# A change to a kernel

A Trainium2 kernel in Tile. Each change is traced through the code before it is run; then its result is given, and at the end why.

## The inputs

From the reference program:

~~~python
kernel_name = 'mk_hybrid_d2_jaxref_r8_948e2f'
~~~

The reference program's inputs, by name, type and shape:

~~~text
L0_attn_a_x: float32 [2, 1024, 128]
L0_attn_a_query_proj: float32 [16, 64, 128]
L0_attn_a_key_proj: float32 [128, 64]
L0_attn_a_value_proj: float32 [128, 64]
L0_attn_a_output_proj: float32 [128, 16, 64]
L0_attn_b_w_q: float32 [16, 64, 128]
L0_attn_b_w_k: float32 [16, 64, 128]
L0_attn_b_w_v: float32 [16, 64, 128]
L0_attn_b_w_o: float32 [128, 1024]
L0_ffn_weight: float32 [128, 128]
L0_ffn_bias: float32 [128]
L1_attn_a_Wq: float32 [128, 16, 64]
L1_attn_a_Wkv_down: float32 [128, 32]
L1_attn_a_Wk_up: float32 [32, 16, 64]
L1_attn_a_Wv_up: float32 [32, 16, 64]
L1_attn_a_Wout: float32 [16, 64, 128]
L1_attn_b_Q_w: float32 [16, 128, 64]
L1_attn_b_Q_b: float32 [16, 64]
L1_attn_b_K_w: float32 [16, 128, 64]
L1_attn_b_K_b: float32 [16, 64]
L1_attn_b_V_w: float32 [16, 128, 64]
L1_attn_b_V_b: float32 [16, 64]
L1_attn_b_O_w: float32 [16, 64, 128]
L1_attn_b_O_b: float32 [128]
L1_ffn_router: float32 [128, 8]
L1_ffn_experts_gate: float32 [8, 128, 64]
L1_ffn_experts_up: float32 [8, 128, 64]
L1_ffn_experts_down: float32 [8, 64, 128]
L1_ffn_shared_gate: float32 [128, 128]
L1_ffn_shared_up: float32 [128, 128]
L1_ffn_shared_down: float32 [128, 128]
~~~

## The kernel

This version passes the check below. Lines that stand in the diff are not repeated here, as marked.

~~~python
from collections import deque
from contextlib import ExitStack
import concourse.bass as bass
import concourse.tile as tile
from concourse import mybir
from concourse.masks import make_identity
from concourse._compat import with_exitstack
F32 = mybir.dt.float32
BF16 = mybir.dt.bfloat16
I32 = mybir.dt.int32
AF = mybir.ActivationFunctionType
ALU = mybir.AluOpType
AX = mybir.AxisListType
PSUM = bass.MemoryType.PSUM
P = 128
B, S, D = 2, 1024, 128
NT = S // P
H, DH = 16, 64
NPAIR = H // 2
QB = 512
NQB = S // QB
TPB = QB // P
AB = 256
NAB = S // AB
TPA = AB // P
NE, DE = 8, 64
LD = 32
MXB = 32
NEG = -float(2.0**100)
SCALE = 1.0 / 8.0
LAG = 2
@with_exitstack
def kernel_body(ctx: ExitStack, tc: tile.TileContext, a: dict, out: bass.AP):
    nc = tc.nc
# ... lines 35 to 48 stand in the diff
    for b in range(B):
        xb = xpool.tile([P, NT, D], F32, tag=f"x{b}", name=f"x{b}")
        for g in range(NT // TPB):
            nc.sync.dma_start(
                out=xb[:, g * TPB : (g + 1) * TPB, :],
                in_=a["x"][b, g * QB : (g + 1) * QB, :].rearrange("(t p) d -> p t d", p=P),
            )
        x_sb.append(xb)
    def load_attn(names):
        w = {}
        for key, src in names.items():
            ap = a[src]
            if key == "wo":
                t = wpool.tile([P, NPAIR, D], F32, tag="wo", name=f"wo_{src}")
                nc.sync.dma_start(out=t, in_=ap.rearrange("(c p) d -> p c d", p=P))
            elif key == "wk2":
                t = wpool.tile([D, 2, DH], F32, tag=key, name=f"{key}_{src}")
                for h in range(2):
                    nc.sync.dma_start(out=t[:, h, :], in_=ap)
            else:
                t = wpool.tile(list(ap.shape), F32, tag=key, name=f"{key}_{src}")
                nc.sync.dma_start(out=t, in_=ap)
            w[key] = t
        return w
    w_names = [
        {"wk2": "l0a_wk", "wv1": "l0a_wv", "wq": "l0a_wq"},
        {"wq": "l0b_wq", "wk": "l0b_wk", "wv": "l0b_wv"},
        {"wq": "l1a_wq", "wk": "l1a_wk", "wv": "l1a_wv"},
        {"wq": "l1b_wq", "wk": "l1b_wk", "wv": "l1b_wv"},
    ]
    wo_names = ["l0a_wo", "l0b_wo", "l1a_wo", "l1b_wo"]
    weights = {0: load_attn(w_names[0])}
    wo = {0: load_attn({"wo": wo_names[0]})["wo"]}
    ident = const.tile([P, P], F32, tag="ident", name="ident")
    make_identity(nc, ident)
    unit_f = work.tile([P, 2, P], F32, tag="f512", name="unit_f", bufs=6)
    over_f = work.tile([P, 2, P], F32, tag="f512", name="over_f", bufs=6)
    nc.gpsimd.memset(unit_f, 0.0)
    nc.gpsimd.memset(over_f, 0.0)
    for r in (slice(0, DH), slice(DH, P)):
        for f in range(2):
            nc.gpsimd.affine_select(
                out=unit_f[r, f, :], in_=unit_f[r, f, :], pattern=[[-1, P]],
                compare_op=ALU.not_equal, fill=1.0, base=f * DH, channel_multiplier=1,
            )
            nc.gpsimd.affine_select(
                out=over_f[r, f, :], in_=over_f[r, f, :], pattern=[[-1, P]],
                compare_op=ALU.is_ge, fill=NEG, base=f * DH, channel_multiplier=1,
            )
    unit = const.tile([P, 2, P], BF16, tag="unit", name="unit")
    over = const.tile([P, 2, P], BF16, tag="over", name="over")
    nc.vector.tensor_copy(unit, unit_f)
    nc.vector.tensor_copy(over, over_f)
    sel = const.tile([NE, NE // 2, 2, DE], F32, tag="sel", name="sel")
    nc.gpsimd.memset(sel, 1.0)
    nc.gpsimd.affine_select(
        out=sel, in_=sel, pattern=[[-2, NE // 2], [-1, 2], [0, DE]], compare_op=ALU.is_equal,
        fill=0.0, base=0, channel_multiplier=1,
    )
    lower = const.tile([P, NE, NE], F32, tag="lower", name="lower")
    nc.gpsimd.memset(lower, 1.0)
    nc.gpsimd.affine_select(
        out=lower, in_=lower, pattern=[[1, NE], [-1, NE]], compare_op=ALU.is_gt,
        fill=0.0, base=0, channel_multiplier=0,
    )
    def load_const(name, shape, src, eng=nc.gpsimd):
        t = const.tile(shape, F32, tag=name, name=name)
        eng.dma_start(out=t, in_=src)
        return t
    ffn_w = load_const("ffn_w", [P, D], a["ffn_w"])
    ffn_bias = load_const("ffn_bias", [P, D], a["ffn_b"].partition_broadcast(P))
# ... lines 120 to 126 stand in the diff
    m_up = load_const("m_up", [D, NE * DE], a["m_up"])
    m_down = load_const("m_down", [P, NE // 2, D], a["m_down"].rearrange("(c p) d -> p c d", p=P))
    m_sgate = load_const("m_sgate", [D, P], a["m_sgate"])
    m_sup = load_const("m_sup", [D, P], a["m_sup"])
    m_sdown = load_const("m_sdown", [P, D], a["m_sdown"])
    def layernorm(xt, nm):
        st = small.tile([P, TPB, nc.vector.BN_STATS_DIM], F32, tag="bst", name=f"bst_{nm}")
        mv = small.tile([P, TPB, 2], F32, tag="bmv", name=f"bmv_{nm}")
        for t in range(TPB):
            nc.vector.bn_stats(out=st[:, t, :], in_=xt[:, t, :])
            nc.vector.bn_aggr(out=mv[:, t, :], in_=st[:, t, :])
        va = small.tile([P, TPB], F32, tag="lnva", name=f"lnva_{nm}")
        y = small.tile([P, TPB], F32, tag="lny", name=f"lny_{nm}")
        t2 = small.tile([P, TPB], F32, tag="lnt", name=f"lnt_{nm}")
        nc.vector.tensor_scalar(out=va, in0=mv[:, :, 1], scalar1=1e-5, scalar2=None, op0=ALU.add)
        nc.vector.tensor_scalar(
            out=t2.bitcast(I32), in0=va.bitcast(I32), scalar1=1, scalar2=None,
            op0=ALU.arith_shift_right,
        )
        nc.vector.tensor_scalar(
            out=y.bitcast(I32), in0=t2.bitcast(I32), scalar1=-1.0, scalar2=float(0x5F3759DF),
            op0=ALU.mult, op1=ALU.add,
        )
        for _ in range(3):
            nc.gpsimd.tensor_tensor(out=t2, in0=y, in1=y, op=ALU.mult)
            nc.gpsimd.tensor_tensor(out=t2, in0=t2, in1=va, op=ALU.mult)
            nc.gpsimd.tensor_scalar(
# ... lines 154 to 166 stand in the diff
            nc.tensor.transpose(pt[:, t * P : (t + 1) * P], xn[:, t, :], ident)
        nc.scalar.copy(xT, pt)
    def group(b, g):
        return x_sb[b][:, g * TPB : (g + 1) * TPB, :]
    def mx_round(src, n, nm):
        nb = n // MXB
        blk = src.rearrange("p (c k) -> p c k", k=MXB)
        sc = small.tile([P, QB // MXB], F32, tag="mxs", name=f"mxs_{nm}")
        rs = small.tile([P, QB // MXB], F32, tag="mxr", name=f"mxr_{nm}")
        nc.vector.tensor_reduce(
            out=sc[:, :nb], in_=blk, axis=AX.X, op=ALU.max, apply_absolute_value=True
        )
        nc.vector.tensor_scalar(
            out=sc[:, :nb], in0=sc[:, :nb], scalar1=1.0 / 7.5, scalar2=1e-30,
            op0=ALU.mult, op1=ALU.max,
        )
        nc.vector.reciprocal(out=rs[:, :nb], in_=sc[:, :nb])
        def tmp(k):
            return work.tile([P, QB], F32, tag="f512", name=f"mx{k}_{nm}", bufs=6)[:, :n]
        y, m, t, r = tmp("y"), tmp("m"), tmp("t"), tmp("r")
        nc.vector.tensor_tensor(
            out=y.rearrange("p (c k) -> p c k", k=MXB), in0=blk,
            in1=rs[:, :nb].unsqueeze(2).to_broadcast([P, nb, MXB]), op=ALU.mult,
        )
        nc.vector.tensor_scalar(
# ... lines 192 to 199 stand in the diff
        yield None
        nc.vector.tensor_tensor(out=t, in0=r, in1=y, op=ALU.subtract)
        nc.vector.scalar_tensor_tensor(out=t, in0=t, scalar=16.0, in1=m, op0=ALU.mult, op1=ALU.is_ge)
        yield None
        nc.vector.scalar_tensor_tensor(out=t, in0=t, scalar=0.125, in1=m, op0=ALU.mult, op1=ALU.mult)
        nc.vector.tensor_tensor(out=r, in0=r, in1=t, op=ALU.subtract)
        nc.vector.tensor_tensor(
            out=y.rearrange("p (c k) -> p c k", k=MXB), in0=r.rearrange("p (c k) -> p c k", k=MXB),
            in1=sc[:, :nb].unsqueeze(2).to_broadcast([P, nb, MXB]), op=ALU.mult,
        )
        yield y
    ffn_wT = const.tile([P, D], F32, tag="ffn_wT", name="ffn_wT")
    def quantize_weight():
        for wd in mx_round(ffn_w, D, "w"):
            if wd is None:
                yield
        pw = ps_m.tile([P, QB], F32, tag="pm", name="pw")
        nc.tensor.transpose(pw[:, :D], wd, ident)
        nc.scalar.copy(ffn_wT, pw[:, :D])
        yield
# ... lines 220 to 233 stand in the diff
                po[:, t, :], lhsT=xT[:, t * P : (t + 1) * P], rhs=ffn_wT, start=True, stop=True
            )
        o = work.tile([P, TPB, D], F32, tag="t512", name=f"fo_{k}")
        nc.vector.tensor_tensor(
# ... lines 238 to 252 stand in the diff
                pr[:, t, :], lhsT=xT[:, t * P : (t + 1) * P], rhs=m_router, start=True, stop=True
            )
        mx = small.tile([P, TPB], F32, tag="rmx", name=f"rmx_{k}")
        nc.vector.tensor_reduce(out=mx, in_=pr, axis=AX.X, op=ALU.max)
        pb = small.tile([P, TPB, NE], F32, tag="rpb", name=f"rpb_{k}")
        nc.vector.tensor_tensor(
# ... lines 259 to 271 stand in the diff
        eq = work.tile([P, TPB, NE, NE], F32, tag="req", name=f"req_{k}", bufs=1)
        nc.vector.tensor_tensor(out=gt, in0=pj, in1=pe, op=ALU.is_gt)
        nc.vector.tensor_tensor(out=eq, in0=pj, in1=pe, op=ALU.is_equal)
# ... lines 275 to 281 stand in the diff
        coef = small.tile([P, TPB, NE], F32, tag="rcf", name=f"rcf_{k}")
        nc.vector.scalar_tensor_tensor(
            out=coef, in0=rank, scalar=1.5, in1=pb, op0=ALU.is_lt, op1=ALU.mult
        )
# ... lines 286 to 294 stand in the diff
            wu = m_up[:, c * P : (c + 1) * P] if c < NE // 2 else m_sup
            gg = ps_m.tile([P, QB], F32, tag="pm", name=f"gg_{k}_{c}")
            nc.tensor.matmul(gg, lhsT=wg, rhs=xT, start=True, stop=True)
            sg = work.tile([P, QB], F32, tag="t512", name=f"sg_{k}_{c}")
            nc.scalar.activation(sg, gg, AF.Tanh, scale=0.5)
# ... lines 300 to 306 stand in the diff
            nc.vector.scalar_tensor_tensor(
                out=hc, in0=sg, scalar=0.5, in1=uu, op0=ALU.mult, op1=ALU.mult
            )
            hid.append(hc)
            if c < NE // 2:
                cb = ps_m.tile([P, QB], F32, tag="pm", name=f"cb_{k}_{c}")
                nc.tensor.matmul(
                    cb, lhsT=sel[:, c].rearrange("e h d -> e (h d)"), rhs=coefT,
# ... lines 315 to 321 stand in the diff
                nc.tensor.matmul(
                    po[:, t, :], lhsT=hid[c][:, t * P : (t + 1) * P],
                    rhs=m_down[:, c, :] if c < NE // 2 else m_sdown,
# ... lines 325 to 337 stand in the diff
        dict(nm="c", causal=True, kind="latent", ffn=moe_group, fnm="m"),
        dict(nm="d", causal=True, kind="bias", ffn=moe_group, fnm="n"),
    ]
    xTs, kvs, attnT, qT, kT, vs = {}, {}, {}, {}, {}, {}
# ... lines 342 to 351 stand in the diff
        if L["kind"] == "latent":
            lT = work.tile([LD, S], F32, tag="latT", name=f"latT_{k}", bufs=2)
            for hf in range(NQB):
                pl = ps_m.tile([LD, QB], F32, tag="pm", name=f"pl_{k}_{hf}")
                cols = slice(hf * QB, (hf + 1) * QB)
                nc.tensor.matmul(pl, lhsT=wkvd, rhs=xT[:, cols], start=True, stop=True)
                nc.scalar.copy(lT[:, cols], pl)
                yield
            kvs[li, b] = lT
        if L["kind"] == "shared":
            kk = qkp.tile([P, S], F32, tag="k", name=f"k_{k}")
            for hf in range(NQB):
                pk = ps_m.tile([P, QB], F32, tag="pm", name=f"pk_{k}_{hf}")
                cols = slice(hf * QB, (hf + 1) * QB)
                nc.tensor.matmul(
                    pk, lhsT=w["wk2"].rearrange("p h d -> p (h d)"), rhs=xT[:, cols],
                    start=True, stop=True,
                )
                nc.scalar.copy(kk[:, cols], pk)
                yield
            v = qkp.tile([P, NT, 2, DH], F32, tag="v", name=f"v_{k}")
            pv = ps_m.tile([P, NT, DH], F32, tag="pm", name=f"pv_{k}")
            for t in range(NT):
                nc.tensor.matmul(
                    pv[:, t, :], lhsT=xT[:, t * P : (t + 1) * P], rhs=w["wv1"],
                    start=True, stop=True,
                )
            nc.scalar.copy(v[:, :, 0, :], pv)
            nc.vector.tensor_copy(v[:, :, 1, :], pv)
            yield
            for p in range(NPAIR):
                kT[li, b, p], vs[li, b, p] = kk, v
    def project(u):
        li, b, p = u
        L, w = layers[li], weights[li]
        k = f"{L['nm']}{b * NPAIR + p}"
        hd = slice(p * P, (p + 1) * P)
        q = qT[u] = qkp.tile([P, S], F32, tag="q", name=f"q_{k}")
        for hf in range(NQB):
            cols = slice(hf * QB, (hf + 1) * QB)
            pp = ps_m.tile([P, QB], F32, tag="pm", name=f"pq_{k}_{hf}")
            nc.tensor.matmul(
                pp, lhsT=w["wq"][:, hd], rhs=xTs[li, b][:, cols], start=True, stop=True
            )
            if L["kind"] == "bias":
                nc.vector.tensor_scalar(
                    out=q[:, cols], in0=pp, scalar1=b_q[:, p : p + 1], scalar2=SCALE,
                    op0=ALU.add, op1=ALU.mult,
                )
            else:
                nc.vector.tensor_scalar(
                    out=q[:, cols], in0=pp, scalar1=SCALE, scalar2=None, op0=ALU.mult
                )
            yield
        if L["kind"] == "shared":
            return
        kk = kT[u] = qkp.tile([P, S], F32, tag="k", name=f"k_{k}")
        for hf in range(NQB):
            cols = slice(hf * QB, (hf + 1) * QB)
            pp = ps_m.tile([P, QB], F32, tag="pm", name=f"pk_{k}_{hf}")
            nc.tensor.matmul(
                pp, lhsT=w["wk"][:, hd], rhs=kvs[li, b][:, cols], start=True, stop=True
            )
            if L["kind"] == "bias":
                nc.scalar.activation(kk[:, cols], pp, AF.Identity, bias=b_k[:, p : p + 1])
            else:
                nc.scalar.copy(kk[:, cols], pp)
            yield
        v = vs[u] = qkp.tile([P, NT, 2, DH], F32, tag="v", name=f"v_{k}")
        for hf in range(NQB):
            pv = ps_m.tile([P, TPB, P], F32, tag="pm", name=f"pv_{k}_{hf}")
            for t in range(TPB):
                kt = hf * TPB + t
                nc.tensor.matmul(
                    pv[:, t, :], lhsT=kvs[li, b][:, kt * P : (kt + 1) * P], rhs=w["wv"][:, hd],
# ... lines 427 to 437 stand in the diff
            yield
# ... lines 439 to 576 stand in the diff
        for g in range(NQB):
            yield from finish_group(li, b, g)
        finished.add((li, b))
        if b == B - 1 and li < 3:
            wo[li + 1] = load_attn({"wo": wo_names[li + 1]})["wo"]
        for g in range(NQB):
            yield from L["ffn"](L["fnm"], b, g, li == 3)
        if li < 3:
            yield from start_batch(li + 1, b)
# ... lines 586 to 621 stand in the diff
                for part in parts:
                    drain(part)
                parts = []
                if n + 1 < len(units):
                    nu = units[n + 1]
                    if nu[:2] != u[:2]:
                        if nu[0] not in weights:
                            weights[nu[0]] = load_attn(w_names[nu[0]])
                        while nu[:2] not in xTs:
# ... lines 631 to 658 stand in the diff
        "x": i["L0_attn_a_x"],
        "l0a_wq": i["L0_attn_a_query_proj"].transpose(2, 0, 1).reshape(dm, H * DH),
        "l0a_wk": i["L0_attn_a_key_proj"],
        "l0a_wv": i["L0_attn_a_value_proj"],
        "l0a_wo": i["L0_attn_a_output_proj"].transpose(1, 2, 0).reshape(H * DH, dm),
        "l0b_wq": i["L0_attn_b_w_q"].transpose(2, 0, 1).reshape(dm, H * DH),
        "l0b_wk": i["L0_attn_b_w_k"].transpose(2, 0, 1).reshape(dm, H * DH),
        "l0b_wv": i["L0_attn_b_w_v"].transpose(2, 0, 1).reshape(dm, H * DH),
        "l0b_wo": i["L0_attn_b_w_o"].transpose(1, 0),
        "ffn_w": i["L0_ffn_weight"],
        "ffn_b": i["L0_ffn_bias"],
        "l1a_wq": i["L1_attn_a_Wq"].reshape(dm, H * DH),
        "l1a_wkvd": i["L1_attn_a_Wkv_down"],
        "l1a_wk": i["L1_attn_a_Wk_up"].reshape(LD, H * DH),
        "l1a_wv": i["L1_attn_a_Wv_up"].reshape(LD, H * DH),
        "l1a_wo": i["L1_attn_a_Wout"].reshape(H * DH, dm),
        "l1b_wq": i["L1_attn_b_Q_w"].transpose(1, 0, 2).reshape(dm, H * DH),
        "l1b_wk": i["L1_attn_b_K_w"].transpose(1, 0, 2).reshape(dm, H * DH),
        "l1b_wv": i["L1_attn_b_V_w"].transpose(1, 0, 2).reshape(dm, H * DH),
# ... lines 678 to 684 stand in the diff
        "m_up": i["L1_ffn_experts_up"].transpose(1, 0, 2).reshape(dm, NE * DE),
        "m_down": i["L1_ffn_experts_down"].reshape(NE * DE, dm),
        "m_sgate": i["L1_ffn_shared_gate"],
        "m_sup": i["L1_ffn_shared_up"],
        "m_sdown": i["L1_ffn_shared_down"],
    }
def kernel(**inputs):
    import numpy as _np
    import concourse.bacc as _bacc
    import concourse.tile as _tile
    from concourse import mybir as _mybir
    from concourse.bass_utils import run_bass_kernel_spmd as _run
    nc = _bacc.Bacc("TRN2", target_bir_lowering=False, num_devices=1)
    arrays, aps = {}, {}
    for name, v in _layouts({n: _np.asarray(v) for n, v in inputs.items()}).items():
        v = _np.ascontiguousarray(v)
        arrays[f"in_{name}"] = v
        aps[name] = nc.dram_tensor(
            f"in_{name}", v.shape, _mybir.dt.from_np(v.dtype), kind="ExternalInput"
        ).ap()
    out = nc.dram_tensor("out_0", (B, S, D), _mybir.dt.float32, kind="ExternalOutput").ap()
    with _tile.TileContext(nc) as tc:
        kernel_body(tc, aps, out)
    r = _run(nc, [arrays], core_ids=[0])
    return r.results[0]["out_0"]
~~~

## The check

Each version is built for the chip and then run in the instruction-level simulator with its race detector on. The run must end, and the outputs must be finite and agree with the reference within bounds. A version can fail by a data race, a semaphore race, a deadlock, NaN or inf, wrong values, a read of memory that it has not written, or a refusal by the build. The simulator fills memory that was never written with NaN and refuses most reads of bytes that still belong to an earlier tile. Tile gives a tile its slot at its first write; tiles of one tag take their slots in the order in which the code first writes them, while other ready work may be reordered; a deadlock over slots is found when the kernel is built.

## Change 1, to the kernel above

~~~diff
--- before.py
+++ after.py
@@ -35,14 +35,14 @@
     const = ctx.enter_context(tc.tile_pool(name="const", bufs=1))
     wpool = ctx.enter_context(tc.tile_pool(name="attn_w", bufs=1))
     xpool = ctx.enter_context(tc.tile_pool(name="x", bufs=1))
-    lnp = ctx.enter_context(tc.tile_pool(name="ln", bufs=2))
+    lnp = ctx.enter_context(tc.tile_pool(name="ln", bufs=1))
     work = ctx.enter_context(tc.tile_pool(name="work", bufs=2))
     small = ctx.enter_context(tc.tile_pool(name="small", bufs=4))
     qkp = ctx.enter_context(tc.tile_pool(name="qk", bufs=2))
     attp = ctx.enter_context(tc.tile_pool(name="att", bufs=1))
     probp = ctx.enter_context(tc.tile_pool(name="prob", bufs=LAG + 1))
-    probTp = ctx.enter_context(tc.tile_pool(name="probT", bufs=4))
-    ps_s = ctx.enter_context(tc.tile_pool(name="ps_s", bufs=2, space=PSUM))
+    probTp = ctx.enter_context(tc.tile_pool(name="probT", bufs=1))
+    ps_s = ctx.enter_context(tc.tile_pool(name="ps_s", bufs=1, space=PSUM))
     ps_av = ctx.enter_context(tc.tile_pool(name="ps_av", bufs=1, space=PSUM))
     ps_m = ctx.enter_context(tc.tile_pool(name="ps_m", bufs=3, space=PSUM))
     x_sb = []
@@ -120,7 +120,7 @@
     wkvd = load_const("wkvd", [D, LD], a["l1a_wkvd"])
     b_q = load_const("b_q", [P, NPAIR], a["l1b_bq"])
     b_k = load_const("b_k", [P, NPAIR], a["l1b_bk"])
-    b_v = load_const("b_v", [P, H * DH], a["l1b_bv"].partition_broadcast(P))
+    b_v = load_const("b_v", [P, NPAIR], a["l1b_bv"])
     b_o = load_const("b_o", [P, D], a["l1b_bo"].partition_broadcast(P))
     m_router = load_const("m_router", [D, NE], a["m_router"])
     m_gate = load_const("m_gate", [D, NE * DE], a["m_gate"])
@@ -154,13 +154,14 @@
                 out=t2, in0=t2, scalar1=-0.5, scalar2=1.5, op0=ALU.mult, op1=ALU.add
             )
             nc.gpsimd.tensor_tensor(out=y, in0=y, in1=t2, op=ALU.mult)
+        yield None
         xn = lnp.tile([P, TPB, D], F32, tag="xn", name=f"xn_{nm}")
         for t in range(TPB):
             nc.vector.tensor_scalar(
                 out=xn[:, t, :], in0=xt[:, t, :], scalar1=mv[:, t, 0:1], scalar2=y[:, t : t + 1],
                 op0=ALU.subtract, op1=ALU.mult,
             )
-        return xn
+        yield xn
     def transpose_into(xT, xn, nm):
         pt = ps_m.tile([P, QB], F32, tag="pm", name=f"pt_{nm}")
         for t in range(TPB):
@@ -192,8 +193,8 @@
             out=m.bitcast(I32), in0=y.bitcast(I32), scalar1=0x7F800000, scalar2=None,
             op0=ALU.bitwise_and,
         )
+        yield None
         nc.vector.tensor_scalar(out=m, in0=m, scalar1=1.0, scalar2=None, op0=ALU.max)
-        yield None
         big = 1.5 * 2.0**20
         nc.vector.scalar_tensor_tensor(out=t, in0=m, scalar=big, in1=y, op0=ALU.mult, op1=ALU.add)
         nc.vector.scalar_tensor_tensor(out=r, in0=m, scalar=-big, in1=t, op0=ALU.mult, op1=ALU.add)
@@ -220,14 +221,15 @@
     def dense_group(nm, b, g, last):
         k = f"{nm}{b}{g}"
         xt = group(b, g)
-        xn = layernorm(xt, k)
-        yield
+        for xn in layernorm(xt, k):
+            yield 0.7
         for xd in mx_round(xn.rearrange("p t d -> p (t d)"), QB, k):
             if xd is None:
-                yield
+                yield 0.7
+        yield 0.7
         xT = lnp.tile([P, QB], F32, tag="xTf", name=f"xT_{k}")
         transpose_into(xT, xd.rearrange("p (t d) -> p t d", d=D), k)
-        yield
+        yield 0.7
         po = ps_m.tile([P, TPB, D], F32, tag="pm", name=f"po_{k}")
         for t in range(TPB):
             nc.tensor.matmul(
@@ -238,15 +240,15 @@
             out=o, in0=po, in1=ffn_bias.unsqueeze(1).to_broadcast([P, TPB, D]), op=ALU.add
         )
         nc.gpsimd.tensor_tensor(out=xt, in0=xt, in1=o, op=ALU.add)
-        yield
+        yield 0.7
     def moe_group(nm, b, g, last):
         k = f"{nm}{b}{g}"
         xt = group(b, g)
         xT = lnp.tile([P, QB], F32, tag="xTf", name=f"xT_{k}")
-        xn = layernorm(xt, k)
-        yield
+        for xn in layernorm(xt, k):
+            yield 0.6
         transpose_into(xT, xn, k)
-        yield
+        yield 0.6
         pr = ps_m.tile([P, TPB, NE], F32, tag="pm", name=f"pr_{k}")
         for t in range(TPB):
             nc.tensor.matmul(
@@ -259,13 +261,14 @@
             out=pb, in0=pr, in1=mx.unsqueeze(2).to_broadcast([P, TPB, NE]), op=ALU.subtract
         )
         nc.scalar.activation(pb, pb, AF.Exp)
+        yield 0.6
         sm = small.tile([P, TPB], F32, tag="rsm", name=f"rsm_{k}")
         nc.vector.tensor_reduce(out=sm, in_=pb, axis=AX.X, op=ALU.add)
         nc.vector.reciprocal(out=sm, in_=sm)
         nc.vector.tensor_tensor(
             out=pb, in0=pb, in1=sm.unsqueeze(2).to_broadcast([P, TPB, NE]), op=ALU.mult
         )
-        yield
+        yield 0.6
         pe = pb.unsqueeze(3).to_broadcast([P, TPB, NE, NE])
         pj = pb.unsqueeze(2).to_broadcast([P, TPB, NE, NE])
         gt = work.tile([P, TPB, NE, NE], F32, tag="rgt", name=f"rgt_{k}", bufs=1)
@@ -275,7 +278,7 @@
         nc.vector.tensor_tensor(
             out=eq, in0=eq, in1=lower.unsqueeze(1).to_broadcast([P, TPB, NE, NE]), op=ALU.mult
         )
-        yield
+        yield 0.6
         nc.vector.tensor_tensor(out=gt, in0=gt, in1=eq, op=ALU.add)
         rank = small.tile([P, TPB, NE], F32, tag="rrk", name=f"rrk_{k}")
         nc.vector.tensor_reduce(out=rank, in_=gt, axis=AX.X, op=ALU.add)
@@ -286,9 +289,9 @@
         pc = ps_m.tile([NE, QB], F32, tag="pm", name=f"pc_{k}")
         for t in range(TPB):
             nc.tensor.transpose(pc[:, t * P : (t + 1) * P], coef[:, t, :], ident)
-        coefT = work.tile([NE, QB], F32, tag="cfT", name=f"cfT_{k}")
+        coefT = work.tile([NE, QB], F32, tag="cfT", name=f"cfT_{k}", bufs=1)
         nc.scalar.copy(coefT, pc)
-        yield
+        yield 0.6
         hid = []
         for c in range(NE // 2 + 1):
             wg = m_gate[:, c * P : (c + 1) * P] if c < NE // 2 else m_sgate
@@ -300,7 +303,7 @@
             nc.vector.scalar_tensor_tensor(
                 out=sg, in0=sg, scalar=1.0, in1=gg, op0=ALU.add, op1=ALU.mult
             )
-            yield
+            yield 0.6
             uu = ps_m.tile([P, QB], F32, tag="pm", name=f"uu_{k}_{c}")
             nc.tensor.matmul(uu, lhsT=wu, rhs=xT, start=True, stop=True)
             hc = work.tile([P, QB], F32, tag="f512", name=f"hid_{k}_{c}", bufs=6)
@@ -315,7 +318,7 @@
                     start=True, stop=True,
                 )
                 nc.vector.tensor_tensor(out=hc, in0=hc, in1=cb, op=ALU.mult)
-            yield
+            yield 0.6
         po = ps_m.tile([P, TPB, D], F32, tag="pm", name=f"po_{k}")
         for t in range(TPB):
             for c in range(NE // 2 + 1):
@@ -325,13 +328,13 @@
                     start=(c == 0), stop=(c == NE // 2),
                 )
             if t % 2:
-                yield
+                yield 0.6
         nc.vector.tensor_tensor(out=xt, in0=xt, in1=po, op=ALU.add)
         if last:
             nc.sync.dma_start(
                 out=out[b, g * QB : (g + 1) * QB, :].rearrange("(t p) d -> p t d", p=P), in_=xt
             )
-        yield
+        yield 0.6
     layers = [
         dict(nm="a", causal=False, kind="shared", ffn=dense_group, fnm="f"),
         dict(nm="b", causal=True, kind="full", ffn=dense_group, fnm="g"),
@@ -342,10 +345,10 @@
     def start_batch(li, b):
         L, w = layers[li], weights.get(li)
         k = f"{L['nm']}{b}"
-        xT = lnp.tile([P, S], F32, tag="xT", name=f"xT_{k}")
+        xT = lnp.tile([P, S], F32, tag="xT", name=f"xT_{k}", bufs=2)
         for g in range(NQB):
-            xn = layernorm(group(b, g), f"{k}_{g}")
-            yield
+            for xn in layernorm(group(b, g), f"{k}_{g}"):
+                yield
             transpose_into(xT[:, g * QB : (g + 1) * QB], xn, f"{k}_{g}")
             yield
         xTs[li, b] = kvs[li, b] = xT
@@ -427,11 +430,7 @@
                     start=True, stop=True,
                 )
             o = v[:, hf * TPB : (hf + 1) * TPB].rearrange("p t h d -> p t (h d)")
-            if L["kind"] == "bias":
-                nc.vector.tensor_tensor(
-                    out=o, in0=pv, in1=b_v[:, hd].unsqueeze(1).to_broadcast([P, TPB, P]), op=ALU.add
-                )
-            elif hf == 0:
+            if hf == 0:
                 nc.scalar.copy(o, pv)
             else:
                 nc.vector.tensor_copy(o, pv)
@@ -439,138 +438,148 @@
     def tag_of(u):
         li, b, p = u
         return f"{layers[li]['nm']}{b * NPAIR + p}"
-    probT = {}
+    ROWS = [slice(h * DH, (h + 1) * DH) for h in range(2)]
+    FULL_STEPS = [[qt] for qt in range(NT)]
+    CAUSAL_STEPS = [[7], [6, 0], [5, 1], [4, 2], [3]]
+    FULL_BANKS = [[0, 1], [2, 3]]
+    CAUSAL_BANKS = [[0, 3], [1, 2]]
+    probT, pv_of = {}, {}
+    def keys(u, qt):
+        return qt + 1 if layers[u[0]]["causal"] else NT
     def scores(u, qts):
         causal = layers[u[0]]["causal"]
         k = f"{tag_of(u)}_{qts[0]}"
         q, kk = qT[u], kT[u]
-        sc = [
-            ps_s.tile([P, 2 * QB], F32, tag="sc", name=f"sc_{k}_{h}") for h in range(2)
-        ]
-        rows = [slice(h * DH, (h + 1) * DH) for h in range(2)]
-        at = {}
+        sc = ps_s.tile([P, 2, 2 * QB], F32, tag="sc", name=f"sc_{k}")
+        at, o = {}, 0
         for qt in qts:
-            at[qt] = o = {1: P, 3: QB}.get(qt, 0) if causal else 0
-            nk = (qt + 1) * P if causal else S
+            at[qt] = o
+            nk = keys(u, qt) * P
             for c0 in range(0, nk, QB):
                 c1 = min(c0 + QB, nk)
                 diag = causal and c1 == nk
-                for h, r in enumerate(rows):
+                for h, r in enumerate(ROWS):
                     nc.tensor.matmul(
-                        sc[h][:, o + c0 : o + c1], lhsT=q[r, qt * P : (qt + 1) * P],
+                        sc[:, h, o + c0 : o + c1], lhsT=q[r, qt * P : (qt + 1) * P],
                         rhs=kk[r, c0:c1], start=True, stop=not diag,
                     )
                 if diag:
                     d = o + nk - P
-                    for h, r in enumerate(rows):
+                    for h, r in enumerate(ROWS):
                         nc.tensor.matmul(
-                            sc[h][:, d : d + P], lhsT=unit[r, 0, :], rhs=over[r, 0, :],
+                            sc[:, h, d : d + P], lhsT=unit[r, 0, :], rhs=over[r, 0, :],
                             start=False, stop=False,
                         )
-                    for h, r in enumerate(rows):
+                    for h, r in enumerate(ROWS):
                         nc.tensor.matmul(
-                            sc[h][:, d + DH : d + P], lhsT=unit[r, 1, :], rhs=over[r, 1, DH:],
+                            sc[:, h, d + DH : d + P], lhsT=unit[r, 1, :], rhs=over[r, 1, DH:],
                             start=False, stop=True,
                         )
-        nq = len(qts)
-        nmax = small.tile([P, 2, nq], F32, tag="nmax", name=f"nmax_{k}")
-        tot = small.tile([P, 2, nq], F32, tag="tot", name=f"tot_{k}")
-        pr = probp.tile([P, 2, S], F32, tag="pr", name=f"pr_{k}")
-        for h in range(2):
-            for n, qt in enumerate(qts):
-                nk = (qt + 1) * P if causal else S
+            o += nk
+        nmax = small.tile([P, len(qts), 2], F32, tag="nmax", name=f"nmax_{k}")
+        for n, qt in enumerate(qts):
+            c = slice(at[qt], at[qt] + keys(u, qt) * P)
+            for hs in [slice(0, 2)] if n else [slice(0, 1), slice(1, 2)]:
                 nc.vector.tensor_reduce(
-                    out=nmax[:, h, n : n + 1], in_=sc[h][:, at[qt] : at[qt] + nk], axis=AX.X,
-                    op=ALU.max, negate=True,
-                )
-        for h in range(2):
-            for n, qt in enumerate(qts):
-                nk = (qt + 1) * P if causal else S
-                c = slice(at[qt], at[qt] + nk)
+                    out=nmax[:, n, hs], in_=sc[:, hs, c], axis=AX.X, op=ALU.max, negate=True
+                )
+        return dict(u=u, qts=qts, at=at, sc=sc, nmax=nmax, k=k)
+    def exponentials(st):
+        u, k = st["u"], st["k"]
+        tot = st["tot"] = small.tile([P, len(st["qts"]), 2], F32, tag="tot", name=f"tot_{k}")
+        pr = st["pr"] = probp.tile([P, 2, S], F32, tag="pr", name=f"pr_{k}")
+        for n, qt in enumerate(st["qts"]):
+            c = slice(st["at"][qt], st["at"][qt] + keys(u, qt) * P)
+            for h in range(2):
                 nc.scalar.activation(
-                    pr[:, h, c], sc[h][:, c], AF.Exp, bias=nmax[:, h, n : n + 1],
-                    accum_out=tot[:, h, n : n + 1],
-                )
-        return dict(u=u, qts=qts, at=at, pr=pr, tot=tot, k=k)
+                    pr[:, h, c], st["sc"][:, h, c], AF.Exp, bias=st["nmax"][:, n, h : h + 1],
+                    accum_out=tot[:, n, h : h + 1],
+                )
     def normalize(st):
-        causal = layers[st["u"][0]]["causal"]
-        pr, tot, k = st["pr"], st["tot"], st["k"]
-        rec = small.tile([P, 2, len(st["qts"])], F32, tag="rec", name=f"rec_{k}")
-        nc.vector.reciprocal(out=rec, in_=tot)
-        for h in range(2):
-            for n, qt in enumerate(st["qts"]):
-                nk = (qt + 1) * P if causal else S
-                c = slice(st["at"][qt], st["at"][qt] + nk)
+        u, pr, k = st["u"], st["pr"], st["k"]
+        rec = small.tile([P, len(st["qts"]), 2], F32, tag="rec", name=f"rec_{k}")
+        nc.vector.reciprocal(out=rec, in_=st["tot"])
+        for n, qt in enumerate(st["qts"]):
+            c = slice(st["at"][qt], st["at"][qt] + keys(u, qt) * P)
+            for h in range(2):
                 nc.gpsimd.tensor_scalar(
-                    out=pr[:, h, c], in0=pr[:, h, c], scalar1=rec[:, h, n : n + 1], scalar2=1.0,
+                    out=pr[:, h, c], in0=pr[:, h, c], scalar1=rec[:, n, h : h + 1], scalar2=1.0,
                     op0=ALU.mult, op1=ALU.mult,
                 )
     def transposes(st):
         u, pr = st["u"], st["pr"]
         causal = layers[u[0]]["causal"]
-        parts = []
+        parts = [
+            (qt, k0, min(k0 + 2, keys(u, qt)))
+            for qt in st["qts"] for k0 in range(0, keys(u, qt), 2)
+        ]
+        st["parts"], st["first"] = len(parts), (len(parts) + 1) // 2
+        yield
+        for n, (qt, k0, k1) in enumerate(parts):
+            qb, cols = qt // TPA, slice(qt % TPA * P, (qt % TPA + 1) * P)
+            if (u, qb) not in probT:
+                nk = (qb + 1) * TPA if causal else NT
+                full = nk > NT // 2 + 1
+                probT[u, qb] = probTp.tile(
+                    [P, 2, NT if full else nk, AB], F32, tag="prT" if full else f"prT{nk}",
+                    name=f"prT_{tag_of(u)}_{qb}", bufs=2 if full else 1,
+                )
+            pt = ps_m.tile([P, 2, 2, P], F32, tag="pm", name=f"pp_{tag_of(u)}_{qt}_{k0}")
+            for h in range(2):
+                for kt in range(k0, k1):
+                    c0 = st["at"][qt] + kt * P
+                    nc.tensor.transpose(pt[:, h, kt - k0, :], pr[:, h, c0 : c0 + P], ident)
+            o, i = probT[u, qb][:, :, k0:k1, cols], pt[:, :, : k1 - k0, :]
+            if n < st["first"]:
+                nc.scalar.copy(o, i)
+            else:
+                nc.vector.tensor_copy(o, i)
+            yield
+    def weigh(u, qb, bank, kt):
+        li, b, p = u
+        L = layers[li]
+        nkt = keys(u, (qb + 1) * TPA - 1)
+        order = sorted(bank, key=lambda x: done_order[L["causal"]].index(x))
+        if qb == order[0] and kt == 0:
+            pv_of[u] = ps_av.tile([P, 2, AB], F32, tag="av", name=f"av_{tag_of(u)}_{qb}")
+        av, n = pv_of[u], bank.index(qb)
+        c0 = max(0, kt - qb * TPA) * P if L["causal"] else 0
         for h in range(2):
-            for qt in st["qts"]:
-                nkt = qt + 1 if causal else NT
-                parts += [(h, qt, k0, min(k0 + TPB, nkt)) for k0 in range(0, nkt, TPB)]
-        for n, (h, qt, k0, k1) in enumerate(parts):
-            qb, cols = qt // TPA, slice(qt % TPA * P, (qt % TPA + 1) * P)
-            key = (u, h, qb)
-            if key not in probT:
-                probT[key] = probTp.tile(
-                    [P, NT, AB], F32, tag="prT", name=f"prT_{tag_of(u)}_{h}_{qb}"
-                )
-            pt = ps_m.tile([P, TPB, P], F32, tag="pm", name=f"pp_{tag_of(u)}_{h}_{qt}_{k0}")
-            for kt in range(k0, k1):
-                c0 = st["at"][qt] + kt * P
-                nc.tensor.transpose(pt[:, kt - k0, :], pr[:, h, c0 : c0 + P], ident)
-            if n < len(parts) / 2:
-                nc.scalar.copy(probT[key][:, k0:k1, cols], pt[:, : k1 - k0, :])
+            nc.tensor.matmul(
+                av[h * DH : (h + 1) * DH, n, c0:], lhsT=vs[u][:, kt, h, :],
+                rhs=probT[u, qb][:, h, kt, c0:], start=(kt == 0), stop=(kt == nkt - 1),
+            )
+        if qb == order[1] and kt == nkt - 1:
+            if u not in attnT:
+                before = (li, b - 1) if b else (li - 1, B - 1)
+                while before[0] >= 0 and before not in finished:
+                    some(side, 1)
+                attnT[u] = attp.tile([P, NAB, AB], F32, tag=f"at{p}", name=f"attnT_{tag_of(u)}")
+            o = attnT[u][:, bank[0] : bank[1] + 1 : bank[1] - bank[0], :]
+            if L["kind"] == "bias":
+                nc.scalar.activation(o, av, AF.Identity, bias=b_v[:, p : p + 1])
             else:
-                nc.vector.tensor_copy(probT[key][:, k0:k1, cols], pt[:, : k1 - k0, :])
-            yield
-    def weigh(u, qb):
-        li, b, p = u
-        causal = layers[li]["causal"]
-        v = vs[u]
-        k = f"{tag_of(u)}_{qb}"
-        av = ps_av.tile([P, AB], F32, tag="av", name=f"av_{k}")
-        nkt = (qb + 1) * TPA if causal else NT
-        for kt in range(nkt):
-            c0 = max(0, kt - qb * TPA) * P if causal else 0
-            for h in range(2):
-                nc.tensor.matmul(
-                    av[h * DH : (h + 1) * DH, c0:], lhsT=v[:, kt, h, :],
-                    rhs=probT[u, h, qb][:, kt, c0:], start=(kt == 0), stop=(kt == nkt - 1),
-                )
-            if kt == nkt - 1:
-                if qb == 0:
-                    attnT[u] = attp.tile([P, S], F32, tag=f"at{p}", name=f"attnT_{tag_of(u)}")
-                nc.scalar.copy(attnT[u][:, qb * AB : (qb + 1) * AB], av)
-            yield
+                nc.scalar.copy(o, av)
+    done_order = {True: [3, 0, 2, 1], False: [0, 1, 2, 3]}
     def finish_group(li, b, g):
         L = layers[li]
         k = f"{L['nm']}{b}_{g}"
-        po = ps_m.tile([P, TPB, D], F32, tag="pm", name=f"po_{k}")
         for t in range(TPB):
+            po = ps_m.tile([P, D], F32, tag="pm", name=f"po_{k}_{t}")
             r = slice((g * TPB + t) * P, (g * TPB + t + 1) * P)
             for p in range(NPAIR):
                 nc.tensor.matmul(
-                    po[:, t, :], lhsT=attnT[li, b, p][:, r], rhs=wo[li][:, p, :],
-                    start=(p == 0), stop=(p == NPAIR - 1),
-                )
-            if t < TPB - 1:
-                yield
-        xt = group(b, g)
-        if L["kind"] == "bias":
-            o = work.tile([P, TPB, D], F32, tag="t512", name=f"ao_{k}")
-            nc.vector.tensor_tensor(
-                out=o, in0=po, in1=b_o.unsqueeze(1).to_broadcast([P, TPB, D]), op=ALU.add
-            )
-            nc.gpsimd.tensor_tensor(out=xt, in0=xt, in1=o, op=ALU.add)
-        else:
-            nc.vector.tensor_tensor(out=xt, in0=xt, in1=po, op=ALU.add)
-        yield
+                    po, lhsT=attnT[li, b, p].rearrange("p n a -> p (n a)")[:, r],
+                    rhs=wo[li][:, p, :], start=(p == 0), stop=(p == NPAIR - 1),
+                )
+            xt = x_sb[b][:, g * TPB + t, :]
+            if L["kind"] == "bias":
+                o = work.tile([P, D], F32, tag="ao", name=f"ao_{k}_{t}")
+                nc.vector.tensor_tensor(out=o, in0=po, in1=b_o, op=ALU.add)
+                nc.gpsimd.tensor_tensor(out=xt, in0=xt, in1=o, op=ALU.add)
+            else:
+                nc.vector.tensor_tensor(out=xt, in0=xt, in1=po, op=ALU.add)
+            yield 0.5
     finished = set()
     def between(li, b):
         L = layers[li]
@@ -586,36 +595,53 @@
     units = [(li, b, p) for li in range(4) for b in range(B) for p in range(NPAIR)]
     steps = []
     for n, u in enumerate(units):
-        if layers[u[0]]["causal"]:
-            qtss = [[0, 1], [2, 3], [4], [5], [6], [7]]
-        else:
-            qtss = [[qt] for qt in range(NT)]
+        qtss = CAUSAL_STEPS if layers[u[0]]["causal"] else FULL_STEPS
         steps += [(n, u, qts, len(qtss) - i) for i, qts in enumerate(qtss)]
     def drain(gen):
         for _ in gen:
             pass
-    def some(queue, n):
-        while n and queue:
+    def some(queue, share):
+        while share > 0 and queue:
             try:
-                next(queue[0])
-                n -= 1
+                share -= next(queue[0]) or 1.0
             except StopIteration:
                 queue.popleft()
+        return share if queue else 0.0
     side, products, waiting, complete = deque(), deque(), deque(), {}
     def products_of(u, qb):
-        li, b, p = u
-        if qb == 0 and p == 0 and (li, b) != (0, 0):
-            before = (li, b - 1) if b else (li - 1, B - 1)
-            while before not in finished:
-                some(side, 1)
-        yield from weigh(u, qb)
-        if qb == NAB - 1 and p == NPAIR - 1:
-            side.append(between(li, b))
+        causal = layers[u[0]]["causal"]
+        bank = next(x for x in (CAUSAL_BANKS if causal else FULL_BANKS) if qb in x)
+        nkt = keys(u, (qb + 1) * TPA - 1)
+        ends = max(bank, key=done_order[causal].index) == qb
+        return [(u, qb, bank, kt, ends and kt == nkt - 1) for kt in range(nkt)]
+    def weigh_some(n, whole):
+        while n and products:
+            *part, end = products[0]
+            if end and not whole:
+                return n
+            products.popleft()
+            weigh(*part)
+            n -= 1
+            if end:
+                u = part[0]
+                if u[2] == NPAIR - 1 and part[1] == done_order[layers[u[0]]["causal"]][-1]:
+                    side.append(between(u[0], u[1]))
+                return n
+        return 0
+    ctx.enter_context(tc.manual_schedule())
     drain(start_batch(0, 0))
     side += [quantize_weight(), start_batch(0, 1)]
     drain(project(units[0]))
-    parts, last = [], -1
+    parts, last, share = [], -1, 0.0
     for n, u, qts, left in [*steps, *[(None, None, None, 1)] * LAG]:
+        tr = None
+        if n is None or len(waiting) >= LAG:
+            st = waiting.popleft()
+            tr = transposes(st)
+            next(tr)
+            for _ in range(st["first"]):
+                next(tr)
+        quota = 4 if tr else 0
         if n is not None:
             if n != last:
                 last = n
@@ -631,28 +657,33 @@
                             some(side, 1)
                     parts = [project(nu)]
                     more = 2 if layers[nu[0]]["kind"] == "shared" else 6
-            waiting.append(scores(u, qts))
-            normalize(waiting[-1])
-        if n is None or len(waiting) > LAG:
-            st = waiting.popleft()
-            for _ in transposes(st):
-                some(products, 1)
-            key = st["u"], st["qts"][0] // TPA
-            complete[key] = complete.get(key, 0) + len(st["qts"])
-            if complete[key] == TPA:
-                products.append(products_of(*key))
-        else:
-            some(products, 4)
+            new = scores(u, qts)
+        over_quota = weigh_some(min(2, quota), False)
+        quota -= min(2, quota) - over_quota
+        if tr:
+            drain(tr)
+        if n is not None:
+            exponentials(new)
+        quota = weigh_some(quota, True)
         if parts:
-            for _ in range(-(-more // max(1, left - 1))):
-                if next(parts[0], 0) == 0:
-                    parts = []
-                    break
+            for _ in range(1 if left <= 2 else -(-(more - 2) // (left - 2))):
+                next(parts[0], None)
                 more -= 1
-        some(side, 2 if u is None or u[0] == 3 else 1)
+        share = some(side, 1.0 + share)
+        weigh_some(quota, False)
+        if tr:
+            u0, qts0 = st["u"], st["qts"]
+            for qt in qts0:
+                key = u0, qt // TPA
+                complete[key] = complete.get(key, 0) + 1
+                if complete[key] == TPA:
+                    products += products_of(*key)
+        if n is not None:
+            normalize(new)
+            waiting.append(new)
     while products or side:
-        some(products, 1)
-        some(side, 1)
+        weigh_some(1, True)
+        some(side, 0.1)
 def _layouts(i):
     dm = D
     return {
@@ -678,7 +709,7 @@
         "l1b_wo": i["L1_attn_b_O_w"].reshape(H * DH, dm),
         "l1b_bq": i["L1_attn_b_Q_b"].reshape(NPAIR, P).transpose(1, 0),
         "l1b_bk": i["L1_attn_b_K_b"].reshape(NPAIR, P).transpose(1, 0),
-        "l1b_bv": i["L1_attn_b_V_b"].reshape(H * DH),
+        "l1b_bv": i["L1_attn_b_V_b"].reshape(NPAIR, P).transpose(1, 0),
         "l1b_bo": i["L1_attn_b_O_b"],
         "m_router": i["L1_ffn_router"],
         "m_gate": i["L1_ffn_experts_gate"].transpose(1, 0, 2).reshape(dm, NE * DE),
~~~

### Trace

1. Hunks in order.
 - Pools: `ln` to 1 buffer, `probT` and `ps_s` to 1.
 - `b_v` becomes `[P, NPAIR]`.
 - `layernorm` becomes a generator; one `yield` in `mx_round` moves.
 - `dense_group` and `moe_group` yield weights (0.7, 0.6); `cfT` gets one buffer.
 - `start_batch`: `xT` gets `bufs=2`; the value bias leaves `project`.
 - `scores` is one 4-bank tile; `exponentials` is split off; causal steps are re-paired.
 - `transposes` handles both heads; `probT` has tags `prT`, `prT2`, `prT4`.
 - `weigh` puts two query blocks in one `av` bank; `finish_group` works per row tile.
 - The main loop has quotas and `tc.manual_schedule()`; `l1b_bv` is re-laid.

2. Does PSUM fit? `sc` is 2*1024*4 = 8 KiB, 4 banks, one buffer. `av` is 2*256*4 = 2 KiB, 1 bank. `pm` is 3 banks; `pt` is 2*2*128*4 = 2 KiB. Sum 8 banks of 8.

3. Does SBUF fit? Bytes per partition:
 - const 13824, weights 17152, x 8192;
 - ln 2048 + 2048 + 8192 = 12288;
 - work: f512 12288, t512 4096, rgt and req 2048, cfT 2048, latT 8192, ao 1024 = 29696;
 - small, padded to 32 bytes, 896*4 = 3584;
 - qk 24576, att 32768, prob 24576;
 - probT 2*16384 + 4096 + 8192 = 45056.

 Total 211712. The Trainium skill's SBUF page gives 224 KiB less 16 KiB of scratch, about 208 KiB = 212992. It fits with about 1,200 bytes over, on the printed tags; a tag in an omitted line would count against that.

4. Do the score columns cross a bank or clear one another's bits? Step [6,0]: qt 6 has 0:512 and 512:896, qt 0 has 896:1024. [5,1]: 768, then 768:1024. [4,2]: 640, then 640:1024. Each chunk stays in one bank. The `start=True` of qt 0 clears bits in bank 1 of the head, but the group of qt 6 has already closed with `start=False, stop=True`, and clearing leaves data. Head 0 (rows 0-63) writes only banks 0-1 and head 1 (rows 64-127) only banks 2-3, so two row tiles never meet in a bank, a pair that the Trainium skill's PSUM page says software must keep apart.

5. Is everything read from `sc` written? The reduce reads `sc[:, hs, c]` with `c` from `at[qt]` over `keys*P`, exactly the written columns. `hs=slice(0,2)` gives `[P,2,nk]` into `nmax[:, n, hs]` `[P,2]`, legal. All of `tot` is filled by `accum_out` before `reciprocal`. DVE and ACT reads of one bank are ordered by Tile's tracking.

6. Slots of `pr` (3). On an iteration with `len(waiting) >= LAG` one state is popped and `drain(tr)` comes before `exponentials(new)`. Live after that: one waiting plus the new one. Three slots suffice. `sc` has one slot: `exponentials` of one iteration precedes the next `scores`.

7. Can `probT` deadlock, a slot being wanted before its last reader is issued? Full layer: qb0 complete after qt 1. The qt 2 iteration allocates qb1 and weighs kt 0..3; the qt 3 iteration weighs 2 then 2, kt 4..7. The qt 4 iteration allocates qb2 into qb0's slot, already read out. For qb1 the end item kt 7 falls in `weigh_some(quota, True)` in the qt 5 iteration, before qt 6 needs its slot.

8. Causal, T0..T4 = [7],[6,0],[5,1],[4,2],[3]. Blocks complete as 3 (T1), 0 (T2), 2 (T3), 1 (T4), matching `done_order`. T2 and T3 weigh the 8 items of qb3. T4: `False` takes qb0 kt 0, stops at the end item and returns 1; quota 4-(2-1) = 3; `True` takes kt 1 and returns 2; the last call takes qb2 kt 0, 1. Next unit: T0' takes qb2 kt 2..5, T1' takes qb1's four. `prT`: qb3' at T0' needs qb3's slot (done T3); qb2' at T2' needs qb2's (done T0'). `prT2` is wanted again at T1' (done T4), `prT4` at T3' (done T1'). From the full layer: its qb3 finishes at T1, before T2 allocates. No cycle.

9. `v` with 2 buffers: the next unit's v needs the previous unit's slot, last read at T1' = iteration s3. Project parts: s0 takes ceil(4/3)=2 (q), s1 one (k0), s2 one (k1), s3 one (v0). At s3 `weigh_some(quota, True)` stands above the `parts` loop, so the last read comes first. q and k slots were read by `scores` of an earlier unit.

10. Does the shared `av` bank lose sums? Bank [0,3]: qb3 runs kt 0..7 to `stop`, then qb0 starts; its clear touches bits only. kt=0 has c0=0, so all 256 columns have bits before the partial ones (kt 1 of qb0, c0=128). The heads write partitions 0-63 and 64-127, separate quadrants. The partial reads, e.g. kt 7 of qb3 at 128:, were written by qt 7. `bank.index` and the slice `0:4:3` both give order 0, 3, so `attnT` has query order for `"p n a -> p (n a)"`.

11. Does `attnT` overwrite data still wanted? The loop `while before[0] >= 0 and before not in finished: some(side, 1)` issues the earlier `finish_group` first. `between` is queued when qb equals the last of `done_order` (3 or 1), which is also an end item, so the loop has something to run.

12. Bias: rows of `pr` are normalised, so adding `b_v` after the sum equals adding it to v. Partition h*64+d of pair p matches `reshape(NPAIR, P).transpose(1, 0)`; the bias is a `[P,1]` operand on ACT.

13. Do single `xn`, `xTf`, `cfT` slots deadlock? `some` always advances `queue[0]`, so side generators never overlap, and each uses its tile before the next is written. `for xn in layernorm(...)` leaves the last value, the tile. MoE `po` is held over `yield 0.6`; other `pm` tiles close within their step, and two slots from the free pool remain.

14. Latent layer: `kvs` holds `xT` until `lT` is done. Could `project` of (2,0,0) read it early? `between(1,0)` costs about 23 shares, and roughly 32 iterations pass before that unit's projection starts. It has finished.

15. `tc.manual_schedule()` is not described; what it does is not guessed at. In code order every slot found above is released before it is wanted, so plain program order has no cycle.

16. Weighing: no fault stands. The riskiest new access is the reuse of `prT` at T2' and of `v` at s3, closed by `quota = weigh_some(quota, True)` above the parts loop. Remaining risk is the space margin of about 1,200 bytes and the unseen scheduling call. The forecast is a pass.

Verdict before the run: it passes the check (chance of passing: 82 in 100).

### Result

The version passed the check. It also gave the right result on a Trainium2 chip.

## Why change 1 passed

A near version deadlocked:

~~~text
DeadlockException: Deadlock detected!
Tile wo_l0b_wo_7554 (needed by I-7555, InstDMACopy from kernel.py::63) is waiting for a slot of tag 'wo' of pool 'attn_w' (bufs=1); all of that tag's slots are held by wo_l0a_wo_107.
Tile pp_b0_6_4_7258 (needed by I-7259, InstMatmult from kernel.py::531) is waiting for a slot of tag 'pm' of pool 'ps_m' (bufs=3); all of that tag's slots are held by pp_b0_6_0_7246, pp_b0_6_2_7252, pv_b1_0_7234.
Tile v_b1_7233 (needed by I-7239, InstTensorCopy from kernel.py::434) is waiting for a slot of tag 'v' of pool 'qk' (bufs=2); all of that tag's slots are held by v_a1_962, v_b0_6880.
[cut]
~~~

From that version to this one:

~~~diff
--- before.py
+++ after.py
@@ -540,5 +540,4 @@
         L = layers[li]
         nkt = keys(u, (qb + 1) * TPA - 1)
-        order = sorted(bank, reverse=L["causal"] and bank[0] == 0)
         order = sorted(bank, key=lambda x: done_order[L["causal"]].index(x))
         if qb == order[0] and kt == 0:
@@ -626,5 +625,5 @@
             if end:
                 u = part[0]
-                if u[2] == NPAIR - 1 and part[1] in (1, 3) and part[1] == done_order[layers[u[0]]["causal"]][-1]:
+                if u[2] == NPAIR - 1 and part[1] == done_order[layers[u[0]]["causal"]][-1]:
                     side.append(between(u[0], u[1]))
                 return n
@@ -668,8 +667,6 @@
         quota = weigh_some(quota, True)
         if parts:
-            for _ in range(-(-more // max(1, left - 1))):
-                if next(parts[0], 0) == 0:
-                    parts = []
-                    break
+            for _ in range(1 if left <= 2 else -(-(more - 2) // (left - 2))):
+                next(parts[0], None)
                 more -= 1
         share = some(side, 1.0 + share)
~~~

The tightest place is the two-slot `v` tag. Two iterations into a unit the previous unit's last products are still unread, so the next unit's `v` is kept until after `quota = weigh_some(quota, True)` in the fourth iteration, s3.

The passing pacing, with `more` 6 and `left` 5 to 1, takes 2, 1, 1, 1, 1 parts: q0 q1, k0, k1, v0, v1. So v0 comes in s3, after those reads.

The near version's `-(-more // max(1, left - 1))` takes 2, 2, 1, 1, putting v0 in s2. There only kt 0..3 of the last full unit's qb 3 have been weighed; kt 4..7, which read `v_a1`, come in s3.

The message fits. `v_b1` waits on `v_a1` and `v_b0`. `pv_b1_0` therefore keeps one `pm` slot. In s3 the first copies of `pp_b0_6_0` and `pp_b0_6_2` are `nc.scalar.copy`, likely queued behind the blocked `v` copy, so `pp_b0_6_4` finds no slot. The products that would free `v_a1` follow it in code order. The stalled `wo` load waits on the same chain.

The rule, a slot's last read must be issued before the tile that reuses it where that read would otherwise be kept, in code order, behind work held up by the blocked write, comes from the code and the message. The other two edits are inert: `order` is overwritten at once, and the last of `done_order` is always 1 or 3.

The trace in hindsight. Step 9 decided it: it counts the parts as 2, 1, 1, then v0 at s3, and sets that beside `weigh_some(quota, True)` above the loop. Recounted, that is right, and the near version's deadlock is exactly v0 one iteration earlier. Step 8 supplies the full-to-causal case that the message shows ("its qb3 finishes at T1").

The PSUM and SBUF sums recount to 8 banks and 211712 bytes.

Step 15 rested on an undescribed call, `tc.manual_schedule()`. The pass shows that the build finds no slot cycle and that the space suffices; the chip run gave the right result. Step 14's share count recounts on the printed yields: 4 for the two `finish_group` calls, 11.2 for the two `dense_group` calls and 8 for `start_batch` make 23.2.

To carry over. When the pace of a generator that writes into a small rotating tag changes, count for each iteration when the new tile is first written and when the slot's old tile is last read, including at the change from one layer's step list to another's.
